# Batched loading of clamped ids, and a new division of the per-pair mixing-weight work between the Scalar and Vector engines

A Trainium2 kernel in raw Bass, reviewed for correctness before it was run.

## The reference

~~~python
import numpy as np
import jax
import jax.numpy as jnp
def _softmax(x, axis=-1):
    return jax.nn.softmax(x, axis=axis)
def _gelu(x):
    return jax.nn.gelu(x, approximate=True)
def _silu(x):
    return jax.nn.silu(x)
def _sigmoid(x):
    return jax.nn.sigmoid(x)
def _layernorm(x, axis=-1, eps=1e-05):
    m = jnp.mean(x, axis=axis, keepdims=True)
    v = jnp.var(x, axis=axis, keepdims=True)
    return (x - m) / jnp.sqrt(v + eps)
def _scatter_add(tgt, idx, src, axis=0):
    return tgt.at[idx].add(src)
def _segment_sum(src, seg, n):
    return jax.ops.segment_sum(src, seg, n)
kernel_name = 'mk_cond_resid_d2_seqx_r4_0ffcd6'
def setup_inputs(seed: int=0):
    np.random.seed(seed)
    _w = jnp.asarray
    def _rec_inputs():
        import jax
        import jax.numpy as jnp
        _rk = jax.random.key(seed)
        x = -0.000125 + 0.9999 * jax.random.normal(jax.random.fold_in(_rk, 1), (128, 64, 1024), jnp.float32)
        _lenS = 64 - jax.random.randint(jax.random.fold_in(_rk, 7), (128,), 0, max(1, 64 // 4) + 1, jnp.int32)
        _lenS2 = 64 - jax.random.randint(jax.random.fold_in(_rk, 8), (128,), 0, max(1, 64 // 4) + 1, jnp.int32)
        itok_B_3_7 = jax.random.randint(jax.random.fold_in(_rk, 11), (128,), 3, 8, jnp.int32)
        itok_B_0_15 = jax.random.randint(jax.random.fold_in(_rk, 12), (128,), 0, 16, jnp.int32)
        return (x, itok_B_3_7, itok_B_0_15)
    x, itok_B_3_7, itok_B_0_15 = _rec_inputs()
    def _L0_cond_setup():
        import jax, jax.numpy as jnp
        import numpy as np
        RANK = 16
        ALPHA = 16.0
        SCALING = ALPHA / RANK
        N_ADAPTERS = 8
        IN_F = 1024
        OUT_F = 1024
        BATCH = 4
        SEQ = 512
        key = jax.random.key(seed)
        kx, ka, kb, ki = jax.random.split(key, 4)
        x = jax.random.normal(kx, (BATCH, SEQ, IN_F), dtype=jnp.float32)
        A = jax.random.normal(ka, (N_ADAPTERS, OUT_F, RANK), dtype=jnp.float32) * 0.02
        B = jax.random.normal(kb, (N_ADAPTERS, RANK, IN_F), dtype=jnp.float32) * 0.02
        adapter_ids = jax.random.randint(ki, (BATCH,), 0, N_ADAPTERS, dtype=jnp.int32)
        return {'x': x, 'A': A, 'B': B, 'adapter_ids': adapter_ids}
    _L0_cond_all = _L0_cond_setup()
    _L0_cond_in = {k: v for k, v in _L0_cond_all.items() if k in ('A', 'B')}
    del _L0_cond_all
    def _L1_cond_setup():
        import jax, jax.numpy as jnp
        import numpy as np
        NUM_CONDITIONS = 16
        IN_CH = 64
        OUT_CH = 64
        B = 64
        T = 1024
        key = jax.random.key(seed)
        k_x, k_w, k_c = jax.random.split(key, 3)
        x = jax.random.normal(k_x, (B, IN_CH, T), dtype=jnp.float32)
        bound = float(np.sqrt(6.0 / IN_CH))
        weights = jax.random.uniform(k_w, (NUM_CONDITIONS, IN_CH, OUT_CH), dtype=jnp.float32, minval=-bound, maxval=bound)
        condition = jax.random.randint(k_c, (B,), 0, NUM_CONDITIONS, dtype=jnp.int64)
        return {'x': x, 'weights': weights, 'condition': condition}
    _L1_cond_all = _L1_cond_setup()
    _L1_cond_in = {k: v for k, v in _L1_cond_all.items() if k in ('weights',)}
    del _L1_cond_all
    return {'x': x, 'itok_B_3_7': itok_B_3_7, 'itok_B_0_15': itok_B_0_15, 'L0_cond_A': _L0_cond_in['A'], 'L0_cond_B': _L0_cond_in['B'], 'L1_cond_weights': _L1_cond_in['weights']}
def reference(x, itok_B_3_7, itok_B_0_15, L0_cond_A, L0_cond_B, L1_cond_weights):
    import jax
    import jax.numpy as jnp
    def _L0_cond_ref(x, A, B, adapter_ids):
        import jax, jax.numpy as jnp
        import numpy as np
        RANK = 16
        ALPHA = 16.0
        SCALING = ALPHA / RANK
        N_ADAPTERS = 8
        IN_F = 1024
        OUT_F = 1024
        BATCH = 4
        SEQ = 512
        B_sel = B[adapter_ids]
        A_sel = A[adapter_ids]
        Bx = jnp.einsum('bni,bri->bnr', x, B_sel)
        out = jnp.einsum('bnr,bor->bno', Bx, A_sel)
        return out * SCALING
    def _L1_cond_ref(x, weights, condition):
        import jax, jax.numpy as jnp
        import numpy as np
        NUM_CONDITIONS = 16
        IN_CH = 64
        OUT_CH = 64
        B = 64
        T = 1024
        W = weights[condition]
        return jnp.einsum('bct,bcd->bdt', x, W)
    x = x + _L0_cond_ref(x, L0_cond_A, L0_cond_B, itok_B_3_7)
    x = x + _L1_cond_ref(x, L1_cond_weights, itok_B_0_15)
    return x
_drawn_inputs = setup_inputs
def setup_inputs(seed=0):
    import zlib
    import numpy as np
    out = dict(_drawn_inputs(seed))
    spreads = {}
    factors = {}
    for name, (base, spread) in spreads.items():
        noise = np.random.default_rng([zlib.crc32(name.encode()), seed]).standard_normal(out[name].shape)
        drawn = base * np.exp(spread * noise) if base else spread * noise
        out[name] = jnp.asarray(drawn.astype(out[name].dtype))
    for name, factor in factors.items():
        out[name] = (out[name] * factor).astype(out[name].dtype)
    return out
~~~

## The kernel before

This version passed the check below.

~~~python
from contextlib import ExitStack
import concourse.bass as bass
from concourse import mybir
ALU = mybir.AluOpType
F32 = mybir.dt.float32
F32R = mybir.dt.float32r
I32 = mybir.dt.int32
P = 128
PAIR = 2
RING = 4
BANK = 512
SLOTS = 4
TILE_COLS = 32
def cond_resid_kernel(nc, x, adapter_id, mix_id, lora_a, lora_b, mix_w, ident, pair_mask, spread, low_rows, slot_part,
                      chunk_rows, out):
    batches, C, T = x.shape
    adapters, _, R = lora_a.shape
    mixes = mix_w.shape[0]
    pairs = batches // PAIR
    K = T // P
    H = T // BANK
    KH = K // H
    AH = adapters // H
    PART = P // PAIR
    assert C == PART and adapters * R == P and PAIR * SLOTS * R == P and PAIR * R == TILE_COLS
    assert pairs % RING == 0 and H == 2
    x_dram = x.rearrange("(n b) c t -> n (b c) t", b=PAIR)
    out_dram = out.rearrange("(n b) c t -> n (b c) t", b=PAIR)
    with ExitStack() as ctx:
        def sb(name, shape, dt=F32):
            return ctx.enter_context(nc.sbuf_tensor(name, shape, dt))
        def psum(name, shape):
            return ctx.enter_context(nc.psum_tensor(name, shape, F32))
        def sem(name):
            return ctx.enter_context(nc.semaphore(name))
        ids = sb("ids", [1, 2, batches], I32)
        identity = sb("identity", [P, P])
        pair_diag = sb("pair_diag", [P, P])
        spread_sb = sb("spread_sb", [P, P])
        low_sb = sb("low_sb", [P, 1])
        slot_sb = sb("slot_sb", [P, 2, P])
        chunk_sb = sb("chunk_sb", [P, K])
        pick_chunk = sb("pick_chunk", [P, K, 2, P], F32R)
        a_turned = sb("a_turned", [P, 2, T], F32R)
        a_rows = sb("a_rows", [P, adapters, K, R])
        b_rows = sb("b_rows", [P, T])
        b_table = sb("b_table", [P, K, adapters, R])
        a_table = sb("a_table", [P, adapters, T], F32R)
        w_full = sb("w_full", [P, mixes, C])
        w_parts = sb("w_parts", [P, mixes, 2, C], F32R)
        x_sb = sb("x_sb", [P, RING, T])
        x_hi = sb("x_hi", [P, RING, T], F32R)
        x_lo = sb("x_lo", [P, RING, T], F32R)
        x_t = sb("x_t", [P, 2, K, P])
        b_pair = sb("b_pair", [P, 2, K, PAIR, R])
        w_pair = sb("w_pair", [P, 2, P])
        w_pair_parts = sb("w_pair_parts", [P, 2, 2, P], F32R)
        a_pair = sb("a_pair", [P, 2, T], F32R)
        bx_t = sb("bx_t", [P, P])
        bx = sb("bx", [P, P])
        v_hi = sb("v_hi", [P, P], F32R)
        v_pair = sb("v_pair", [P, 2, P], F32R)
        y_sb = sb("y_sb", [P, RING, T])
        ps_xt = psum("ps_xt", [P, 2, BANK])
        ps_out = psum("ps_out", [P, 2, H, BANK])
        ps_bx = psum("ps_bx", [P, BANK])
        ps_sv = psum("ps_sv", [P, 2, P])
        ps_s, ps_v = ps_sv[:, 0, :], ps_sv[:, 1, :]
        consts_loaded = sem("consts_loaded")
        a_loaded = sem("a_loaded")
        b_loaded = sem("b_loaded")
        w_loaded = sem("w_loaded")
        zeroed = sem("zeroed")
        bt_turned = sem("bt_turned")
        bt_copied = sem("bt_copied")
        chunks_ready = sem("chunks_ready")
        at_turned = sem("at_turned")
        at_high = sem("at_high")
        at_low = sem("at_low")
        at_spread = sem("at_spread")
        at_copied = [sem("at_copied_act"), sem("at_copied_dve")]
        w_table = sem("w_table")
        x_loaded = [sem(f"x_loaded{s}") for s in range(RING)]
        xt_turned = sem("xt_turned")
        xt_copied = sem("xt_copied")
        bx_summed = sem("bx_summed")
        bx_masked = sem("bx_masked")
        bx_spread = sem("bx_spread")
        bx_copied = sem("bx_copied")
        v_made = sem("v_made")
        v_high = sem("v_high")
        v_split = sem("v_split")
        x_high = sem("x_high")
        x_low = sem("x_low")
        b_picked = sem("b_picked")
        w_picked = sem("w_picked")
        a_picked = sem("a_picked")
        w_used = sem("w_used")
        out_summed = sem("out_summed")
        y_copied = sem("y_copied")
        y_stored = [sem(f"y_stored{s}") for s in range(RING)]
        block = ctx.enter_context(nc.Block())
        def spread_bank(g):
            return ps_out[:, g // H % 2, g % H, :]
        def a_table_part(g):
            k, h = g // H, g % H
            return a_table[:, h * AH:(h + 1) * AH, :].rearrange("p n (o k) -> p k n o", k=K)[:, k, :, :]
        def past(eng, semaphore, count):
            if not isinstance(count, int) or count > 0:
                eng.wait_ge(semaphore, count)
        def turns(eng, step, ahead, first=1):
            for s in range(-ahead, RING * first):
                step(s // RING, s % RING)
            with eng.Fori(first, pairs // RING - 1) as turn:
                for s in range(RING):
                    step(turn, s)
            for s in range(RING):
                step(pairs // RING - 1, s)
        def exists(turn, s):
            return not isinstance(turn, int) or 0 <= turn * RING + s < pairs
        def batch_id(eng, which, turn, s, b):
            top = (adapters, mixes)[which] - 1
            at = (turn * RING + s) * PAIR + b
            return eng.value_load(ids[0:1, which, bass.ds(at, 1)], min_val=0, max_val=top)
        @block.sync
        def _(sp):
            sp.dma_start(ids[0:1, 0, :], adapter_id.rearrange("(a b) -> a b", a=1)).then_inc(consts_loaded, 16)
            sp.dma_start(ids[0:1, 1, :], mix_id.rearrange("(a b) -> a b", a=1)).then_inc(consts_loaded, 16)
            for dst, src in ((identity, ident), (pair_diag, pair_mask), (spread_sb, spread), (low_sb, low_rows),
                             (slot_sb, slot_part), (chunk_sb, chunk_rows)):
                sp.dma_start(dst[:], src).then_inc(consts_loaded, 16)
            sp.dma_start(b_rows[:], lora_b.rearrange("n r i -> (n r) i")).then_inc(b_loaded, 16)
            sp.dma_start(a_rows[:].rearrange("p n k r -> p n (k r)"),
                         lora_a.rearrange("n (p k) r -> p n (k r)", k=K)).then_inc(a_loaded, 16)
            for b in range(PAIR):
                sp.dma_start(w_full[b * PART:(b + 1) * PART],
                             mix_w.rearrange("m c d -> c m d")).then_inc(w_loaded, 16)
            def load(turn, s):
                if not exists(turn, s):
                    return
                n = turn * RING + s
                past(sp, xt_turned, H * (n - RING + 1))
                past(sp, x_low, n - RING + 1)
                sp.dma_start(x_sb[:, s % RING, :], x_dram[n]).then_inc(x_loaded[s % RING], 16)
            def store(turn, s):
                if not exists(turn, s):
                    return
                n = turn * RING + s
                past(sp, y_copied, H * (n + 1))
                sp.dma_start(out_dram[n], y_sb[:, s % RING, :]).then_inc(y_stored[s % RING], 16)
            def step(turn, s):
                load(turn, s + 3)
                store(turn, s - 1)
            turns(sp, step, 3)
            store(pairs // RING - 1, RING - 1)
            for s in range(RING):
                sp.wait_ge(y_stored[s], 16 * pairs // RING)
        @block.gpsimd
        def _(pool):
            def step(turn, s):
                n = turn * RING + s + 2
                if exists(turn, s + 2):
                    past(pool, x_high, n + 1)
                    past(pool, w_used, n - RING + 1)
                    q = (s + 2) % RING
                    nc.gpsimd.tensor_tensor(x_lo[:, q, :], x_sb[:, q, :], x_hi[:, q, :].bitcast(F32),
                                            ALU.subtract).then_inc(x_low, 1)
            turns(pool, step, 2)
        @block.scalar
        def _(act):
            for h in range(H):
                act.wait_ge(bt_turned, h + 1)
                nc.scalar.copy(b_table[:, h * KH:(h + 1) * KH].rearrange("p k n r -> p k (n r)"),
                               ps_xt[:, h, :].rearrange("p (k n) -> p k n", k=KH)).then_inc(bt_copied, 1)
            for h in range(H):
                act.wait_ge(at_turned, h + 1)
                nc.scalar.copy(a_turned[:, 0, h * BANK:(h + 1) * BANK], ps_out[:, 0, h, :]).then_inc(at_high, 1)
            for g in range(0, H * K, 2):
                act.wait_ge(at_spread, g + 1)
                nc.scalar.copy(a_table_part(g), spread_bank(g)).then_inc(at_copied[0], 1)
            def pick_b(turn, s):
                if not exists(turn, s):
                    return
                n = turn * RING + s
                picked = [batch_id(act, 0, turn, s, b) for b in range(PAIR)]
                past(act, bx_summed, n - 1)
                for b in range(PAIR):
                    last = nc.scalar.copy(b_pair[:, s % 2, :, b, :].rearrange("p k (n r) -> p k n r", n=1),
                                          b_table[:, :, bass.ds(picked[b], 1), :])
                last.then_inc(b_picked, 1)
            def copy_xt(turn, s, h):
                if not exists(turn, s):
                    return
                n = turn * RING + s
                past(act, xt_turned, H * n + h + 1)
                past(act, bx_summed, n - 1)
                nc.scalar.copy(x_t[:, s % 2, h * KH:(h + 1) * KH, :],
                               ps_xt[:, h, :].rearrange("p (k c) -> p k c", k=KH)).then_inc(xt_copied, 1)
            def copy_y(turn, s, h):
                if not exists(turn, s):
                    return
                n = turn * RING + s
                past(act, out_summed, H * n + h + 1)
                past(act, y_stored[s % RING], 16 * (turn + s // RING))
                nc.scalar.copy(y_sb[:, s % RING, h * BANK:(h + 1) * BANK],
                               ps_out[:, s % 2, h, :]).then_inc(y_copied, 1)
            def step(turn, s):
                n = turn * RING + s
                if exists(turn, s):
                    past(act, bx_spread, n + 1)
                    past(act, v_made, n)
                    nc.scalar.copy(bx[:], ps_s).then_inc(bx_copied, 1)
                copy_y(turn, s - 1, 0)
                copy_xt(turn, s + 1, 0)
                if exists(turn, s):
                    past(act, v_made, n + 1)
                    past(act, v_split, n)
                    nc.scalar.copy(v_hi[:], ps_v).then_inc(v_high, 1)
                copy_y(turn, s - 1, 1)
                copy_xt(turn, s + 1, 1)
                pick_b(turn, s + 2)
            turns(act, step, 2, first=2)
            for h in range(H):
                copy_y(pairs // RING - 1, RING - 1, h)
        @block.vector
        def _(dve):
            nc.vector.memset(w_pair[:], 0.0).then_inc(zeroed, 1)
            nc.vector.memset(w_pair_parts[:].bitcast(F32), 0.0).then_inc(zeroed, 1)
            dve.wait_ge(consts_loaded, 8 * 16)
            dve.wait_ge(w_loaded, PAIR * 16)
            for b in range(PAIR):
                half = slice(b * PART, (b + 1) * PART)
                eye = identity[half, half].rearrange("p (m c) -> p m c", m=1).to_broadcast([PART, mixes, C])
                nc.vector.tensor_tensor(w_full[half], w_full[half], eye, ALU.add).then_inc(w_table, 1)
            dve.wait_ge(w_table, PAIR)
            nc.vector.tensor_copy(w_parts[:, :, 0, :], w_full[:]).then_inc(w_table, 1)
            dve.wait_ge(w_table, PAIR + 1)
            nc.vector.tensor_tensor(w_parts[:, :, 1, :], w_full[:], w_parts[:, :, 0, :].bitcast(F32),
                                    ALU.subtract).then_inc(w_table, 1)
            for k in range(K):
                nc.vector.tensor_scalar(pick_chunk[:, k, :, :], slot_sb[:], chunk_sb[:, k:k + 1], None,
                                        ALU.mult).then_inc(chunks_ready, 1)
            for h in range(H):
                dve.wait_ge(at_high, h + 1)
                nc.vector.tensor_tensor(a_turned[:, 1, h * BANK:(h + 1) * BANK], ps_out[:, 0, h, :],
                                        a_turned[:, 0, h * BANK:(h + 1) * BANK].bitcast(F32),
                                        ALU.subtract).then_inc(at_low, 1)
            for g in range(1, H * K, 2):
                dve.wait_ge(at_spread, g + 1)
                nc.vector.tensor_copy(a_table_part(g), spread_bank(g)).then_inc(at_copied[1], 1)
            dve.wait_ge(w_table, PAIR + 2)
            dve.wait_ge(zeroed, 2)
            for half in at_copied:
                dve.wait_ge(half, H * K // 2)
            def high_x(turn, s):
                if not exists(turn, s):
                    return
                n = turn * RING + s
                past(dve, x_loaded[s % RING], 16 * (turn + s // RING + 1))
                past(dve, w_used, n - RING + 1)
                nc.vector.tensor_copy(x_hi[:, s % RING, :], x_sb[:, s % RING, :]).then_inc(x_high, 1)
            def pick_w(turn, s):
                if not exists(turn, s):
                    return
                n = turn * RING + s
                picked = [batch_id(dve, 1, turn, s, b) for b in range(PAIR)]
                past(dve, w_used, n - 1)
                past(dve, v_made, n - 1)
                for b in range(PAIR):
                    half = slice(b * PART, (b + 1) * PART)
                    nc.vector.tensor_copy(
                        w_pair_parts[half, s % 2, :, half].rearrange("p (m q) d -> p m q d", m=1),
                        w_parts[half, bass.ds(picked[b], 1), :, :])
                    last = nc.vector.tensor_copy(
                        w_pair[half, s % 2, half].rearrange("p (m d) -> p m d", m=1),
                        w_full[half, bass.ds(picked[b], 1), :])
                last.then_inc(w_picked, 1)
            def pick_a(turn, s):
                if not exists(turn, s):
                    return
                n = turn * RING + s
                picked = [batch_id(dve, 0, turn, s, b) for b in range(PAIR)]
                past(dve, out_summed, H * (n - 1))
                for b in range(PAIR):
                    half = slice(b * PART, (b + 1) * PART)
                    last = nc.vector.tensor_copy(
                        a_pair[half, s % 2, :].rearrange("p (n t) -> p n t", n=1),
                        a_table[half, bass.ds(picked[b], 1), :])
                last.then_inc(a_picked, 1)
            def split_v(turn, s):
                if not exists(turn, s):
                    return
                n = turn * RING + s
                past(dve, v_high, n + 1)
                past(dve, out_summed, H * (n - 1))
                nc.vector.scalar_tensor_tensor(out=v_pair[:, s % 2, :], in0=v_hi[:].bitcast(F32),
                                               scalar=low_sb[:, 0:1], in1=ps_v,
                                               op0=ALU.mult, op1=ALU.add).then_inc(v_split, 1)
            def mask_bx(turn, s):
                if not exists(turn, s):
                    return
                n = turn * RING + s
                past(dve, bx_summed, n + 1)
                past(dve, bx_spread, n)
                nc.vector.tensor_tensor(bx_t[:], ps_bx[:, 0:P], pair_diag[:], ALU.mult).then_inc(bx_masked, 1)
            def step(turn, s):
                high_x(turn, s + 2)
                pick_w(turn, s + 1)
                split_v(turn, s)
                pick_a(turn, s + 1)
                mask_bx(turn, s + 1)
            turns(dve, step, 2)
        @block.tensor
        def _(pe):
            pe.wait_ge(consts_loaded, 8 * 16)
            pe.wait_ge(b_loaded, 16)
            for h in range(H):
                for k in range(KH):
                    last = nc.tensor.transpose(ps_xt[:, h, k * P:(k + 1) * P],
                                               b_rows[:, (h * KH + k) * P:(h * KH + k + 1) * P], identity[:])
                last.then_inc(bt_turned, 1)
            pe.wait_ge(a_loaded, 16)
            for h in range(H):
                for n in range(AH):
                    last = nc.tensor.transpose(ps_out[:, 0, h, n * P:(n + 1) * P],
                                               a_rows[:, h * AH + n, :, :].rearrange("p k r -> p (k r)"),
                                               identity[:])
                last.then_inc(at_turned, 1)
            pe.wait_ge(chunks_ready, K)
            pe.wait_ge(at_low, H)
            for g in range(H * K):
                k, h = g // H, g % H
                past(pe, at_copied[g % 2], g // 2 - 1)
                for part in range(2):
                    last = nc.tensor.matmul(spread_bank(g), pick_chunk[:, k, part, :],
                                            a_turned[:, part, h * BANK:(h + 1) * BANK],
                                            start=(part == 0), stop=(part == 1))
                last.then_inc(at_spread, 1)
            for half in at_copied:
                pe.wait_ge(half, H * K // 2)
            pe.wait_ge(bt_copied, H)
            def turn_x(turn, s, h):
                if not exists(turn, s):
                    return
                n = turn * RING + s
                if h == 0:
                    past(pe, x_loaded[s % RING], 16 * (turn + s // RING + 1))
                past(pe, xt_copied, H * (n - 1) + h + 1)
                for k in range(KH):
                    at = (h * KH + k) * P
                    last = nc.tensor.transpose(ps_xt[:, h, k * P:(k + 1) * P],
                                               x_sb[:, s % RING, at:at + P], identity[:])
                last.then_inc(xt_turned, 1)
            def sum_bx(turn, s, h):
                if not exists(turn, s):
                    return
                n = turn * RING + s
                if h == 0:
                    past(pe, b_picked, n + 1)
                    past(pe, bx_masked, n)
                past(pe, xt_copied, H * n + h + 1)
                for k in range(h * KH, (h + 1) * KH):
                    g = k % 4
                    last = nc.tensor.matmul(ps_bx[g * TILE_COLS:(g + 1) * TILE_COLS, 0:P],
                                            b_pair[:, s % 2, k, :, :].rearrange("p b r -> p (b r)"),
                                            x_t[:, s % 2, k, :], start=(h == 0), stop=(h == H - 1),
                                            tile_position=(0, g * TILE_COLS))
                if h == H - 1:
                    last.then_inc(bx_summed, 1)
            def spread_bx(turn, s):
                if not exists(turn, s):
                    return
                n = turn * RING + s
                past(pe, bx_masked, n + 1)
                past(pe, bx_copied, n)
                past(pe, v_split, n)
                nc.tensor.matmul(ps_s, bx_t[:], spread_sb[:], start=True, stop=True).then_inc(bx_spread, 1)
            def make_v(turn, s):
                if not exists(turn, s):
                    return
                n = turn * RING + s
                past(pe, bx_copied, n + 1)
                past(pe, w_picked, n + 1)
                nc.tensor.matmul(ps_v, bx[:], w_pair[:, s % 2, :], start=True, stop=True).then_inc(v_made, 1)
            def mix(turn, s, h):
                if not exists(turn, s):
                    return
                n = turn * RING + s
                if h == 0:
                    past(pe, w_picked, n + 1)
                    past(pe, x_low, n + 1)
                past(pe, y_copied, H * (n - 2) + h + 1)
                cols = slice(h * BANK, (h + 1) * BANK)
                q = s % RING
                hi, lo = w_pair_parts[:, s % 2, 0, :], w_pair_parts[:, s % 2, 1, :]
                nc.tensor.matmul(ps_out[:, s % 2, h, :], hi, x_hi[:, q, cols], start=True, stop=False)
                nc.tensor.matmul(ps_out[:, s % 2, h, :], hi, x_lo[:, q, cols], start=False, stop=False)
                last = nc.tensor.matmul(ps_out[:, s % 2, h, :], lo, x_hi[:, q, cols], start=False, stop=False)
                if h == H - 1:
                    last.then_inc(w_used, 1)
            def add_adapter(turn, s, h):
                if not exists(turn, s):
                    return
                n = turn * RING + s
                if h == 0:
                    past(pe, v_split, n + 1)
                    past(pe, a_picked, n + 1)
                nc.tensor.matmul(ps_out[:, s % 2, h, :], v_pair[:, s % 2, :],
                                 a_pair[:, s % 2, h * BANK:(h + 1) * BANK],
                                 start=False, stop=True).then_inc(out_summed, 1)
            def step(turn, s):
                turn_x(turn, s + 1, 0)
                make_v(turn, s)
                mix(turn, s, 0)
                turn_x(turn, s + 1, 1)
                sum_bx(turn, s + 1, 0)
                mix(turn, s, 1)
                sum_bx(turn, s + 1, 1)
                add_adapter(turn, s, 0)
                add_adapter(turn, s, 1)
                spread_bx(turn, s + 1)
            turns(pe, step, 1)
_INS = ["x", "itok_B_3_7", "itok_B_0_15", "L0_cond_A", "L0_cond_B", "L1_cond_weights"]
def kernel(**inputs):
    import numpy as _np
    import concourse.bacc as _bacc
    from concourse import mybir as _mybir
    from concourse.bass_utils import run_bass_kernel_spmd as _run
    named = {name: _np.ascontiguousarray(inputs[name]) for name in _INS}
    rank = named["L0_cond_A"].shape[2]
    row = _np.arange(P)
    batch_of_tile_row = row % TILE_COLS // rank
    batch_of_row = row // (P // PAIR)
    slot = row // rank % SLOTS
    named["ident"] = _np.eye(P, dtype=_np.float32)
    named["pair_mask"] = (batch_of_tile_row[:, None] == batch_of_row[None, :]).astype(_np.float32)
    named["spread"] = ((batch_of_tile_row[:, None] == batch_of_row[None, :])
                       & (row[:, None] % rank == row[None, :] % rank)).astype(_np.float32)
    named["low_rows"] = -(slot // 2)[:, None].astype(_np.float32)
    same_rank = row[:, None] % rank == row[None, :] % rank
    named["slot_part"] = _np.stack([same_rank & (slot[None, :] % 2 == part) for part in range(2)], 1).astype(_np.float32)
    named["chunk_rows"] = _np.repeat(_np.eye(P // rank, dtype=_np.float32), rank, axis=0)
    nc = _bacc.Bacc("TRN2", target_bir_lowering=False, num_devices=1)
    arrays, args = {}, []
    for name, a in named.items():
        arrays[f"in_{name}_dram"] = a
        args.append(nc.dram_tensor(f"in_{name}_dram", a.shape, _mybir.dt.from_np(a.dtype), kind="ExternalInput").ap())
    shape = named["x"].shape
    args.append(nc.dram_tensor("out_0_dram", shape, _mybir.dt.float32, kind="ExternalOutput").ap())
    cond_resid_kernel(nc, *args)
    r = _run(nc, [arrays], core_ids=[0])
    return r.results[0]["out_0_dram"]
~~~

## The change

The change replaces one-by-one id loads with one multi-value load per user and ring turn. The ids are first clamped to their tables and stored in three rows, offset so that each loop load starts on a multiple of four words. It also drops the precomputed high and low copy of the whole mixing table. The Scalar engine now copies the chosen fp32 weights into `w_pair`, and the Vector engine splits only that pair into high and low fp32r parts.

~~~diff
--- before.py
+++ after.py
@@ -32,9 +32,12 @@
         def psum(name, shape):
             return ctx.enter_context(nc.psum_tensor(name, shape, F32))
         def sem(name):
             return ctx.enter_context(nc.semaphore(name))
-        ids = sb("ids", [1, 2, batches], I32)
+        ids_ahead = (1, 2, 1)
+        ids_top = (adapters, adapters, mixes)
+        ids_raw = sb("ids_raw", [1, 2, batches], I32)
+        ids = sb("ids", [1, 3, batches + 4], I32)
         identity = sb("identity", [P, P])
         pair_diag = sb("pair_diag", [P, P])
         spread_sb = sb("spread_sb", [P, P])
         low_sb = sb("low_sb", [P, 1])
@@ -46,9 +49,8 @@
         b_rows = sb("b_rows", [P, T])
         b_table = sb("b_table", [P, K, adapters, R])
         a_table = sb("a_table", [P, adapters, T], F32R)
         w_full = sb("w_full", [P, mixes, C])
-        w_parts = sb("w_parts", [P, mixes, 2, C], F32R)
         x_sb = sb("x_sb", [P, RING, T])
         x_hi = sb("x_hi", [P, RING, T], F32R)
         x_lo = sb("x_lo", [P, RING, T], F32R)
         x_t = sb("x_t", [P, 2, K, P])
@@ -66,8 +68,10 @@
         ps_bx = psum("ps_bx", [P, BANK])
         ps_sv = psum("ps_sv", [P, 2, P])
         ps_s, ps_v = ps_sv[:, 0, :], ps_sv[:, 1, :]
         consts_loaded = sem("consts_loaded")
+        ids_loaded = sem("ids_loaded")
+        ids_ready = sem("ids_ready")
         a_loaded = sem("a_loaded")
         b_loaded = sem("b_loaded")
         w_loaded = sem("w_loaded")
         zeroed = sem("zeroed")
@@ -93,8 +97,10 @@
         x_high = sem("x_high")
         x_low = sem("x_low")
         b_picked = sem("b_picked")
         w_picked = sem("w_picked")
+        w_high = sem("w_high")
+        w_split = sem("w_split")
         a_picked = sem("a_picked")
         w_used = sem("w_used")
         out_summed = sem("out_summed")
         y_copied = sem("y_copied")
@@ -107,26 +113,40 @@
             return a_table[:, h * AH:(h + 1) * AH, :].rearrange("p n (o k) -> p k n o", k=K)[:, k, :, :]
         def past(eng, semaphore, count):
             if not isinstance(count, int) or count > 0:
                 eng.wait_ge(semaphore, count)
-        def turns(eng, step, ahead, first=1):
-            for s in range(-ahead, RING * first):
-                step(s // RING, s % RING)
+        def turns(eng, step, ahead, first=1, users=()):
+            def steps(turn, s):
+                ids_of = {user: turn_ids(eng, user, turn, s) for user in users}
+                for t in range(s, RING):
+                    step(turn, t, *(ids_of[user].get(t) for user in users))
+            steps(-1, RING - ahead)
+            for turn in range(first):
+                steps(turn, 0)
             with eng.Fori(first, pairs // RING - 1) as turn:
-                for s in range(RING):
-                    step(turn, s)
-            for s in range(RING):
-                step(pairs // RING - 1, s)
+                steps(turn, 0)
+            steps(pairs // RING - 1, 0)
         def exists(turn, s):
             return not isinstance(turn, int) or 0 <= turn * RING + s < pairs
-        def batch_id(eng, which, turn, s, b):
-            top = (adapters, mixes)[which] - 1
-            at = (turn * RING + s) * PAIR + b
-            return eng.value_load(ids[0:1, which, bass.ds(at, 1)], min_val=0, max_val=top)
+        def id_column(user):
+            return ids_ahead[user] % 2 * PAIR
+        def turn_ids(eng, user, turn, s):
+            first = turn * RING + s + ids_ahead[user]
+            steps = range(s, RING)
+            if isinstance(turn, int):
+                steps = [t for t in steps if exists(turn, t + ids_ahead[user])]
+                first = turn * RING + min(steps, default=0) + ids_ahead[user]
+            if not steps:
+                return {}
+            at = first * PAIR + id_column(user)
+            _, values = nc.values_load_multi_w_load_instructions(
+                ids[0:1, user, bass.ds(at, PAIR * len(steps))], engines=[eng.engine], min_val=0,
+                max_val=ids_top[user] - 1, skip_runtime_bounds_check_because="the ids were clamped to the table")
+            return {t: values[PAIR * i:PAIR * (i + 1)] for i, t in enumerate(steps)}
         @block.sync
         def _(sp):
-            sp.dma_start(ids[0:1, 0, :], adapter_id.rearrange("(a b) -> a b", a=1)).then_inc(consts_loaded, 16)
-            sp.dma_start(ids[0:1, 1, :], mix_id.rearrange("(a b) -> a b", a=1)).then_inc(consts_loaded, 16)
+            for kind, source in enumerate((adapter_id, mix_id)):
+                sp.dma_start(ids_raw[0:1, kind, :], source.rearrange("(a b) -> a b", a=1)).then_inc(ids_loaded, 16)
             for dst, src in ((identity, ident), (pair_diag, pair_mask), (spread_sb, spread), (low_sb, low_rows),
                              (slot_sb, slot_part), (chunk_sb, chunk_rows)):
                 sp.dma_start(dst[:], src).then_inc(consts_loaded, 16)
             sp.dma_start(b_rows[:], lora_b.rearrange("n r i -> (n r) i")).then_inc(b_loaded, 16)
@@ -177,13 +197,26 @@
                 nc.scalar.copy(a_turned[:, 0, h * BANK:(h + 1) * BANK], ps_out[:, 0, h, :]).then_inc(at_high, 1)
             for g in range(0, H * K, 2):
                 act.wait_ge(at_spread, g + 1)
                 nc.scalar.copy(a_table_part(g), spread_bank(g)).then_inc(at_copied[0], 1)
-            def pick_b(turn, s):
-                if not exists(turn, s):
-                    return
-                n = turn * RING + s
-                picked = [batch_id(act, 0, turn, s, b) for b in range(PAIR)]
+            act.wait_ge(ids_ready, 3)
+            act.wait_ge(w_table, PAIR)
+            act.wait_ge(zeroed, 1)
+            def pick_w(turn, s, picked):
+                if not exists(turn, s):
+                    return
+                n = turn * RING + s
+                past(act, v_made, n - 1)
+                past(act, w_split, n - 1)
+                for b in range(PAIR):
+                    half = slice(b * PART, (b + 1) * PART)
+                    last = nc.scalar.copy(w_pair[half, s % 2, half].rearrange("p (m d) -> p m d", m=1),
+                                          w_full[half, bass.ds(picked[b], 1), :])
+                last.then_inc(w_picked, 1)
+            def pick_b(turn, s, picked):
+                if not exists(turn, s):
+                    return
+                n = turn * RING + s
                 past(act, bx_summed, n - 1)
                 for b in range(PAIR):
                     last = nc.scalar.copy(b_pair[:, s % 2, :, b, :].rearrange("p k (n r) -> p k n r", n=1),
                                           b_table[:, :, bass.ds(picked[b], 1), :])
@@ -203,9 +236,9 @@
                 past(act, out_summed, H * n + h + 1)
                 past(act, y_stored[s % RING], 16 * (turn + s // RING))
                 nc.scalar.copy(y_sb[:, s % RING, h * BANK:(h + 1) * BANK],
                                ps_out[:, s % 2, h, :]).then_inc(y_copied, 1)
-            def step(turn, s):
+            def step(turn, s, next_adapters, next_mixes):
                 n = turn * RING + s
                 if exists(turn, s):
                     past(act, bx_spread, n + 1)
                     past(act, v_made, n)
@@ -217,27 +250,27 @@
                     past(act, v_split, n)
                     nc.scalar.copy(v_hi[:], ps_v).then_inc(v_high, 1)
                 copy_y(turn, s - 1, 1)
                 copy_xt(turn, s + 1, 1)
-                pick_b(turn, s + 2)
-            turns(act, step, 2, first=2)
+                pick_b(turn, s + 2, next_adapters)
+                pick_w(turn, s + 1, next_mixes)
+            turns(act, step, 2, first=2, users=(1, 2))
             for h in range(H):
                 copy_y(pairs // RING - 1, RING - 1, h)
         @block.vector
         def _(dve):
             nc.vector.memset(w_pair[:], 0.0).then_inc(zeroed, 1)
-            nc.vector.memset(w_pair_parts[:].bitcast(F32), 0.0).then_inc(zeroed, 1)
-            dve.wait_ge(consts_loaded, 8 * 16)
+            dve.wait_ge(ids_loaded, 2 * 16)
+            for user in range(3):
+                nc.vector.tensor_scalar(ids[0:1, user, id_column(user):id_column(user) + batches],
+                                        ids_raw[0:1, user // 2, :], 0, ids_top[user] - 1,
+                                        ALU.max, ALU.min).then_inc(ids_ready, 1)
+            dve.wait_ge(consts_loaded, 6 * 16)
             dve.wait_ge(w_loaded, PAIR * 16)
             for b in range(PAIR):
                 half = slice(b * PART, (b + 1) * PART)
                 eye = identity[half, half].rearrange("p (m c) -> p m c", m=1).to_broadcast([PART, mixes, C])
                 nc.vector.tensor_tensor(w_full[half], w_full[half], eye, ALU.add).then_inc(w_table, 1)
-            dve.wait_ge(w_table, PAIR)
-            nc.vector.tensor_copy(w_parts[:, :, 0, :], w_full[:]).then_inc(w_table, 1)
-            dve.wait_ge(w_table, PAIR + 1)
-            nc.vector.tensor_tensor(w_parts[:, :, 1, :], w_full[:], w_parts[:, :, 0, :].bitcast(F32),
-                                    ALU.subtract).then_inc(w_table, 1)
             for k in range(K):
                 nc.vector.tensor_scalar(pick_chunk[:, k, :, :], slot_sb[:], chunk_sb[:, k:k + 1], None,
                                         ALU.mult).then_inc(chunks_ready, 1)
             for h in range(H):
@@ -247,10 +280,9 @@
                                         ALU.subtract).then_inc(at_low, 1)
             for g in range(1, H * K, 2):
                 dve.wait_ge(at_spread, g + 1)
                 nc.vector.tensor_copy(a_table_part(g), spread_bank(g)).then_inc(at_copied[1], 1)
-            dve.wait_ge(w_table, PAIR + 2)
-            dve.wait_ge(zeroed, 2)
+            dve.wait_ge(ids_ready, 3)
             for half in at_copied:
                 dve.wait_ge(half, H * K // 2)
             def high_x(turn, s):
                 if not exists(turn, s):
@@ -258,29 +290,22 @@
                 n = turn * RING + s
                 past(dve, x_loaded[s % RING], 16 * (turn + s // RING + 1))
                 past(dve, w_used, n - RING + 1)
                 nc.vector.tensor_copy(x_hi[:, s % RING, :], x_sb[:, s % RING, :]).then_inc(x_high, 1)
-            def pick_w(turn, s):
-                if not exists(turn, s):
-                    return
-                n = turn * RING + s
-                picked = [batch_id(dve, 1, turn, s, b) for b in range(PAIR)]
+            def split_w(turn, s):
+                if not exists(turn, s):
+                    return
+                n = turn * RING + s
+                past(dve, w_picked, n + 1)
                 past(dve, w_used, n - 1)
-                past(dve, v_made, n - 1)
-                for b in range(PAIR):
-                    half = slice(b * PART, (b + 1) * PART)
-                    nc.vector.tensor_copy(
-                        w_pair_parts[half, s % 2, :, half].rearrange("p (m q) d -> p m q d", m=1),
-                        w_parts[half, bass.ds(picked[b], 1), :, :])
-                    last = nc.vector.tensor_copy(
-                        w_pair[half, s % 2, half].rearrange("p (m d) -> p m d", m=1),
-                        w_full[half, bass.ds(picked[b], 1), :])
-                last.then_inc(w_picked, 1)
-            def pick_a(turn, s):
-                if not exists(turn, s):
-                    return
-                n = turn * RING + s
-                picked = [batch_id(dve, 0, turn, s, b) for b in range(PAIR)]
+                hi, lo = w_pair_parts[:, s % 2, 0, :], w_pair_parts[:, s % 2, 1, :]
+                nc.vector.tensor_copy(hi, w_pair[:, s % 2, :]).then_inc(w_high, 1)
+                past(dve, w_high, n + 1)
+                nc.vector.tensor_tensor(lo, w_pair[:, s % 2, :], hi.bitcast(F32), ALU.subtract).then_inc(w_split, 1)
+            def pick_a(turn, s, picked):
+                if not exists(turn, s):
+                    return
+                n = turn * RING + s
                 past(dve, out_summed, H * (n - 1))
                 for b in range(PAIR):
                     half = slice(b * PART, (b + 1) * PART)
                     last = nc.vector.tensor_copy(
@@ -302,18 +327,18 @@
                 n = turn * RING + s
                 past(dve, bx_summed, n + 1)
                 past(dve, bx_spread, n)
                 nc.vector.tensor_tensor(bx_t[:], ps_bx[:, 0:P], pair_diag[:], ALU.mult).then_inc(bx_masked, 1)
-            def step(turn, s):
+            def step(turn, s, next_adapters):
                 high_x(turn, s + 2)
-                pick_w(turn, s + 1)
+                split_w(turn, s + 1)
                 split_v(turn, s)
-                pick_a(turn, s + 1)
+                pick_a(turn, s + 1, next_adapters)
                 mask_bx(turn, s + 1)
-            turns(dve, step, 2)
+            turns(dve, step, 2, users=(0,))
         @block.tensor
         def _(pe):
-            pe.wait_ge(consts_loaded, 8 * 16)
+            pe.wait_ge(consts_loaded, 6 * 16)
             pe.wait_ge(b_loaded, 16)
             for h in range(H):
                 for k in range(KH):
                     last = nc.tensor.transpose(ps_xt[:, h, k * P:(k + 1) * P],
@@ -386,9 +411,9 @@
                 if not exists(turn, s):
                     return
                 n = turn * RING + s
                 if h == 0:
-                    past(pe, w_picked, n + 1)
+                    past(pe, w_split, n + 1)
                     past(pe, x_low, n + 1)
                 past(pe, y_copied, H * (n - 2) + h + 1)
                 cols = slice(h * BANK, (h + 1) * BANK)
                 q = s % RING
~~~

## The check

The check is the build for the chip, then a run in the instruction-level simulator with its race detector on. The run must end, and the outputs must be finite and agree with the reference within bounds. The ways it can end:

A. it passes
B. a data race: two accesses to the same memory (SBUF, PSUM or DRAM) that nothing orders, a PSUM bank conflict among them
C. a semaphore race: a wait that different increments can meet, or an increment or clear that is not ordered with a wait and can change what the wait sees
D. deadlock or hang: instructions wait on each other for ever, whether the build finds the cycle, the simulator stops, or the run times out
E. NaN or inf turns up in an output or on the way
F. wrong values: finite, but they differ from the reference by more than the check allows
G. a read of memory that was never written or still holds another tile's data, or an access out of bounds
H. the build refuses the kernel: no space, an operand or instruction that the hardware rules do not allow, or a check of the builder such as low-precision accumulation
I. the chip stops the program with an error

## The review, before the run

The chief risk is the new three-engine chain around `w_pair`, then the id windows, then the builder's view of the multi-value load.

**`w_pair` (two slots).** ACT writes it in `pick_w`. PE reads it in `make_v`, and DVE reads it twice in `split_w`.
- Read after write: `make_v` waits `w_picked, n + 1`, and `split_w` waits the same count.
- Reuse: `pick_w(n)` overwrites the slot of pair n-2. It waits `v_made, n - 1` and `w_split, n - 1`, so both readers of pairs 0..n-2 are finished.
- The off-diagonal zeros come from the DVE memset. ACT waits `zeroed, 1`, so PE and DVE inherit that order through `w_picked`.

**`w_pair_parts`.** The memset is gone, but `hi` and `lo` now each cover all 128 by 128 elements of a slot, so nothing unwritten is read. `lo` reads `hi` only after `past(dve, w_high, n + 1)`. `mix` waits `w_split, n + 1`. Overwriting waits `w_used, n - 1`, which means `mix(n-2)` is done.

**Cycle check.**
- DVE step n reaches `split_w(n+1)`, which needs the end of ACT step n.
- ACT step n needs `turn_x(n+1, 1)` from PE step n. PE reaches it after `mix(n, 0)`, which needs `split_w(n)` from DVE step n-1.
- ACT's `v_hi` copy needs `v_split` n, from DVE step n-1. `copy_y(n-1, 1)` needs `add_adapter(n-1, 1)`, which needs `split_v(n-1)` and `pick_a(n)`, also in DVE step n-1.
- Nothing in ACT step n needs DVE step n, so each edge leads to an earlier step or an earlier instruction.
- At the start, `split_w(0)` waits for `pick_w(0)`. That follows `copy_xt(0, 1)`, which needs only `turn_x`. The chain starts.

**Setup counts.** `ids_loaded` receives 2×16 and is waited at 32. `consts_loaded` now has six DMAs, and both waits say `6 * 16`. `ids_ready` reaches 3, and ACT and DVE both wait 3 before their loads. `w_table` reaches 2, and ACT waits `PAIR`. No wait for the removed increments remains.

**Id windows.** Rows 0 and 2 hold pair n at column 2n+2, written over 2..129. Row 1 holds it at 2n, written over 0..127.
- In the loop every user reads 8·turn+4 to 8·turn+11. At turn 14 that is 116..123.
- In the last turn, users 0 and 2 keep three steps and read 124..129. User 1 keeps two steps and reads 124..127.
- In the prologue, users 0 and 2 read 2..3 and user 1 reads 0..3.
- All of these are written and lie inside 132 columns. Steps without an id pass `None` only where `exists` returns early.
- User 1 looks two pairs ahead and users 0 and 2 look one, matching `pick_b(s + 2)`, `pick_a(s + 1)` and `pick_w(s + 1)`.

**The rewritten `turns`.** `steps(-1, RING - ahead)` followed by whole turns gives the same sequence as before for ahead 1, 2 and 3, and for `first=2`.

**Numerics.** The ACT copy is fp32 to fp32. Splitting after selection gives the same high and low values as splitting the table first. Clamping small int32 ids through fp32 is exact.

**PSUM.** The moved work touches SBUF only. The shared bank of `ps_s` and `ps_v` keeps its guards `bx_copied`, `v_split` and `v_high`. The DVE wait on `v_made` that was removed protected only `w_pair`.

**Space.** `w_parts` frees 8 KiB per partition, and the id rows add about 1.5 KiB. Four semaphores are added in all.

**Least trusted place.** `values_load_multi_w_load_instructions` keeps up to 16 values live through one ACT loop body, beside the wait expressions. A limit on registers or on load width would be a build refusal. The row pitch of 132 words and the column offsets keep loop loads on 16-byte boundaries relative to the tensor's start. The old code already loaded ids at dynamic offsets. Nothing in the text points to a limit being crossed.

Chances: A 85, B 3, C 1, D 3, E 0.5, F 2, G 1.5, H 3.5, I 0.5.

Forecast: A.

## The result

The version passed the check.

## Why

The version passed, and the code gives an order or a count for each risky place.

**`w_pair`.** ACT writes the chosen weights, PE reads them in `make_v`, and DVE reads them twice in `split_w`. For pair n, ACT waits `past(act, v_made, n - 1)` and `past(act, w_split, n - 1)`. Counts of n-1 cover pairs 0 to n-2, which is the previous user of slot n % 2. Between them they name both readers of the old slot. Other waits in this code already give the same order. In step n-1, before `pick_w(n)`, ACT waits for `v_made` n ahead of its `v_hi` copy. It also waits for `out_summed` of pair n-2, and those matmuls stand behind `mix(n-2, 0)`, which waited for `w_split` n-1. The zeros off the diagonal blocks come from the one memset left. `act.wait_ge(zeroed, 1)` orders it before ACT's copies, and the readers inherit that through `w_picked`.

**`w_pair_parts`.** Its memset is gone. That is safe because `hi` and `lo` each now cover all 128 × 128 elements of a slot. Had `split_w` written only the diagonal blocks, as the old `pick_w` did, `mix` would have read bytes nobody wrote. `past(dve, w_high, n + 1)` orders `lo` behind `hi`. `w_used, n - 1` protects the reuse, and `mix` now waits `w_split, n + 1`. `w_picked` no longer says that the parts are written, so a wait on it would not cover them. PE is also behind `mask_bx(n)` by then, through `bx_masked` in `spread_bx(n)`, and `mask_bx(n)` follows `split_w(n)` on DVE.

**Progress.** In DVE step n, `split_w(n+1)` stands before `split_v(n)` and waits for `pick_w(n+1)`, the last call of ACT step n. In PE step n, `turn_x(n+1, 1)` stands before `add_adapter(n, 0)`, which waits for `split_v(n)`. ACT step n needs from PE `spread_bx(n)`, `make_v(n)`, `turn_x(n+1, 1)` and the finished sums of pair n-1, and nothing on those paths needs DVE work later than step n-1, so it finishes without DVE step n. If ACT had copied pair n's output before `pick_w(n+1)`, that copy would wait for `add_adapter(n, ·)`, then `split_v(n)`, then `split_w(n+1)`, then the `pick_w(n+1)` behind it: a cycle.

**Setup counts.** The id DMAs moved to `ids_loaded` (32), so `consts_loaded` gets 6 × 16 = 96. DVE and PE both wait `6 * 16`; a leftover `8 * 16` would never be met. The wait for `w_table, PAIR + 2` went together with its two increments. ACT's setup waits come after its `at_spread` loop. DVE issued those adds, clamps and the memset before `chunks_ready`, which PE needs before `at_spread`, so these waits add no cycle.

**Id windows.** Rows 0 and 2 hold columns 2 to 129, and row 1 holds 0 to 127. The loop reads 8·turn+4 to 8·turn+11, at most 116 to 123. Turn 15 reads 124 to 129 for users 0 and 2, and 124 to 127 for user 1. A full eight-value load there would have reached unwritten columns 130 and 131, and for user 1 also 128 and 129. The filter on `exists` prevents it.

**Numerics.** Selecting before splitting gives the same high and low values as splitting the table first. `make_v` still gets fp32 weights.

**Not settled.** The pass shows that the builder accepts up to sixteen loaded values in ACT's loop body. It does not show how near a limit that is. Whether the padding that puts loop loads at multiples of four words is needed is not run. The drawn ids, 3 to 7 and 0 to 15, are all in range, so the clamp never changed a value. Whether the change is faster is not shown.

## On a chip

Speed is open, including the cost of making `split_v` wait behind `split_w`, and so are the multi-value load and the fp32r products on real hardware; nothing shown covers these. The read of `hi` straight after its write on the same engine is guarded by `w_high`; the Trainium skill's page "VectorE: DVE Perf Modes" reports stale same-engine reads on trn2 where neither a semaphore nor another DVE op stood between the two.

## The review in hindsight

The review was right. Two steps decided it. The first took the three-engine chain around `w_pair` and matched each reader with a wait in `pick_w`. The second walked ACT step n and found that nothing in it needs DVE step n. The window arithmetic at turn 14, in the last turn and in the prologue closed the question of unwritten columns, and the setup counts were checked in full.

The cycle check has a thin spot. It never names the tightest new coupling: `add_adapter(n, 0)` waits for `split_v(n)`, which now stands behind `split_w(n+1)` on DVE and so behind all of ACT step n. The conclusion survives, because PE issues `turn_x(n+1, 1)` before `add_adapter(n, 0)`. Writing that edge out would have shown how close the order comes to a cycle. The check also names `pick_a(n)` for `add_adapter(n-1, 1)`, where the wait `a_picked` n needs only `pick_a(n-1)`, from DVE step n-2; the conclusion does not depend on it.

Its least trusted place, the multi-value load, was a fair choice, since its limits cannot be read from the kernel. The build accepted it.

## What to carry to other kernels

When work on a buffer moves to another engine, list every reader of the old slot and check that the new writer waits for each of them, then walk one steady-state step of all engines to see that no wait leads back to itself. When a memset is dropped, check that the new writes cover every element that is read. When DMAs move to another semaphore, recount both semaphores and every wait on them. When single loads become one wide load, work out the first and last windows with numbers.
